# A change to a kernel

A Trainium2 kernel in raw Bass. Each change is traced through the code before it is run; then its result is given, and at the end why.

## The inputs

From the reference program:

~~~python
kernel_name = 'mk_adaln_d2_jaxref_r8_c8bb19'
~~~

The reference program's inputs, by name, type and shape:

~~~text
L0_attn_x: float32 [8, 512, 128]
L0_attn_w_qkv: float32 [128, 384]
L0_attn_w_proj: float32 [128, 128]
L0_attn_b_proj: float32 [128]
L0_ffn_gate_w: float32 [8, 128]
L0_ffn_expert_gate: float32 [8, 352, 128]
L0_ffn_expert_up: float32 [8, 352, 128]
L0_ffn_expert_down: float32 [8, 128, 352]
L0_ffn_shared_gate: float32 [352, 128]
L0_ffn_shared_up: float32 [352, 128]
L0_ffn_shared_down: float32 [128, 352]
L0_c: float32 [8, 128]
L0_wmod: float32 [128, 768]
L1_attn_w_qkv: float32 [128, 384]
L1_attn_w_proj: float32 [128, 128]
L1_attn_q_gamma: float32 [8]
L1_attn_q_beta: float32 [8]
L1_attn_k_gamma: float32 [8]
L1_attn_k_beta: float32 [8]
L1_ffn_wqkv: float32 [2, 128, 1536]
L1_ffn_q_scale: float32 [2, 64]
L1_ffn_k_scale: float32 [2, 64]
L1_ffn_wo: float32 [2, 512, 128]
L1_ffn_ln_g: float32 [2, 128]
L1_ffn_ln_b: float32 [2, 128]
L1_ffn_w1: float32 [2, 128, 682]
L1_ffn_b1: float32 [2, 682]
L1_ffn_w2: float32 [2, 341, 128]
L1_ffn_b2: float32 [2, 128]
L1_c: float32 [8, 128]
L1_wmod: float32 [128, 768]
~~~

## The kernel

This version passes the check below. Parts that the changes do not touch are left out, as marked.

~~~python
import numpy as np
import concourse.bass as bass
from concourse import mybir
from contextlib import ExitStack
F32 = mybir.dt.float32
BF16 = mybir.dt.bfloat16
U32 = mybir.dt.uint32
ALU = mybir.AluOpType
ACT = mybir.ActivationFunctionType
AX = mybir.AxisListType
B, S, C = 8, 512, 128
SLOTS = 2
NT = S // 128
H, DH = 16, 8
GRP = 4
NG = H // GRP
E, HID = 8, 352
CH = [128, 128, 96]
LH, LD, WIN = 8, 64, 64
DEPTH = 2
GH = 341
GC = [128, 128, 85]
MASKED = -1e30
TERMS = 6
KR = TERMS * DH
MR = KR + 3
HALF = 64
RING = 8
TURN = (2, 3, 0, 1)
def columns(sizes):
    at, out = 0, {}
    for name, n in sizes:
        out[name] = (at, at + n)
        at += n
    return out, at
CONST_SIZES = [("ident", 128), ("center", 128), ("center8", 128), ("inv", 1), ("blk16", H),
               ("iota8", E), ("cos", S), ("sin", S), ("xa", NT * LD),
               ("xb", NT * LD), ("xai", NT * LD), ("xbi", NT * LD)]
SEL_SIZES = [("h", 2 * 128), ("ident", 128), ("mask", 192)]
ATT_SIZES = [("q0", 128), ("qr0", 128), ("k0", 128), ("kr0", 128), ("v0", 128), ("qT1", 128),
             ("kT1", 128), ("v1", 128), ("p0", 128), ("p1", 128)]
MOE_SIZES = [("gate", E), ("g", (E + 1) * HID), ("u", (E + 1) * HID), ("d", (E + 1) * 3 * 128)]
QKV = 4 * 128
FFN_ONE = [("q", QKV), ("k", QKV), ("v", QKV), ("wo", 4 * 128),
           ("w1", 2 * GH), ("w2", 3 * 128)]
VEC_SIZES = [("bproj", 1), ("qg", 1), ("qb", 1), ("kg", 1), ("kb", 1)] + [
    (f"{n}{d}", w) for d in range(DEPTH)
    for n, w in (("qs", LD), ("qsr", LD), ("ks", LD), ("ksr", LD), ("lg", 1), ("lb", 1), ("b1", 6), ("b2", 1))]
FFN_SIZES = [(f"{n}{d}", w) for d in range(DEPTH) for n, w in FFN_ONE]
CC, NC_ = columns(CONST_SIZES)
AC, NA_ = columns(ATT_SIZES)
MC, NM_ = columns(MOE_SIZES)
FC, NF_ = columns(FFN_SIZES)
VC, NV_ = columns(VEC_SIZES)
SC, NS_ = columns(SEL_SIZES)
def constants():
# ... lines 57 to 62 left out
    t["blk16"] = np.tile(np.eye(H), (DH, 1)) / DH
    t["iota8"] = np.tile(np.arange(E), (128, 1))
# ... lines 65 to 77 left out
    two = lambda a, b: np.concatenate([a, b]).reshape(LD, NT, 128).transpose(2, 1, 0).reshape(128, NT * LD)
# ... lines 79 to 96 left out
def schedule(only_head):
# ... lines 98 to 106 left out
    def normalised(l, u):
        return [[(k, 2 * l + 1, u)] for k in ("lc", "ls", "lb")]
    def way_out(l):
        return [[("ot", l, 1, NG - 1)], [("ob", l, 1)], [("y", l, 1)]] + normalised(l, 1)
# ... lines 111 to 123 left out
    def feed_forward(d, u):
        return [("wo", d, u)] + [(k, 4 + d, u) for k in ("lc", "ls", "lb")] + \
            [(k, d, u, c) for k in ("fg", "fa") for c in range(3)] + [("f2", d, u)]
# ... lines 127 to 164 left out
    if only_head:
        end = order = head
    where, count, turn, k, both = {}, [0, 0], 0, 0, True
    before = {}
    for step in order:
# ... lines 170 to 181 left out
def adaln_kernel(nc, x, consts, sel, ones, att_w, moe_w, ffn_w, vec, cT, wmod, out):
    ctx = ExitStack()
    with ctx:
        def sb(name, shape, dt=F32):
            return ctx.enter_context(nc.sbuf_tensor(name, shape, dt))
        sems = []
        def sem(name):
            s = ctx.enter_context(nc.semaphore(name))
            sems.append(s)
            return s
        banks = ctx.enter_context(nc.psum_tensor("banks", [128, 8, 512], F32))
        bank = [banks[:, i, :] for i in range(8)]
# ... lines 194 to 202 left out
        def K(n):
            return cst[:, CC[n][0]:CC[n][1]]
        def AW(n):
            return aw[:, AC[n][0]:AC[n][1]]
        def MW(n):
            return mw[:, MC[n][0]:MC[n][1]]
        def FW(n, d):
            return fw[:, FC[f"{n}{d}"][0]:FC[f"{n}{d}"][1]]
        def V_(n):
            return vc[:, VC[n][0]:VC[n][1]]
        def MOD(l, j, u):
            return modu[:, 7 * l + j, u:u + 1]
        def SEL(n):
            return selb[:, SC[n][0]:SC[n][1]]
# ... lines 217 to 219 left out
        X = [sb(f"X{u}", [128, S]) for u in range(SLOTS)]
        Hh = [sb(f"H{u}", [128, S]) for u in range(SLOTS)]
        G = [sb(f"G{u}", [128, S]) for u in range(SLOTS)]
        SH = [sb(f"SH{u}", [128, S]) for u in range(SLOTS)]
        XC = [sb(f"XC{u}", [128, S]) for u in range(SLOTS)]
        SQ = [sb(f"SQ{u}", [128, S]) for u in range(SLOTS)]
# ... lines 226 to 231 left out
        ARENA = 20480
        ar = sb("stage_memory", [128, ARENA])
        cur = [0]
        def part(n):
            a = cur[0]
            cur[0] += n
            assert cur[0] <= ARENA, cur[0]
            return ar[:, a:a + n]
# ... lines 240 to 243 left out
        PTB = 8
# ... lines 245 to 257 left out
        def piece(u, i, j):
            return parts[u][i][:, 2 - j if i else j, :]
# ... lines 260 to 266 left out
        def small(n):
            a = g_at[0]
            g_at[0] += NT * n
            return [G[u][:, a:a + NT * n].rearrange("p (t e) -> p t e", t=NT) for u in range(SLOTS)]
# ... lines 271 to 299 left out
        scr = nc.dram_tensor("scr_parts", (2, SLOTS, 2, TERMS, DH, H * S), BF16, kind="Internal").ap()
        scr_c = nc.dram_tensor("scr_comb", (SLOTS, E, S), F32, kind="Internal").ap()
# ... lines 302 to 310 left out
        with nc.Block() as block:
            @block.sync
            def _(sp):
                for dst, src in ((selt, sel), (ct, cT), (wm, wmod.rearrange("l p n -> p l n")), (vc[:, :], vec),
                                 (cst[:, :], consts), (aw[:, :], att_w), (mw[:, :], moe_w), (fw[:, :], ffn_w)):
                    sp.dma_start(dst, src).then_inc(s_load, 16)
                sp.wait_ge(s_load, 16 * 8)
            @block.gpsimd
            def _(pool):
                nc.gpsimd.memset(mhalf[:, :], -0.5).then_inc(s_pool0, 1)
                nc.gpsimd.memset(mod[:, :, B:], 0.0).then_inc(s_pool0, 1)
                for u in range(SLOTS):
                    nc.gpsimd.memset(SH[u][:, :], 0.0).then_inc(s_pool0, 1)
            @block.scalar
            def _(act):
                act.wait_ge(s_load, 16 * 8)
                nc.scalar.activation(ct, ct, ACT.Silu).then_inc(s_act0, 1)
            @block.tensor
            def _(pe):
                pe.wait_ge(s_load, 16 * 8)
                pe.wait_ge(s_act0, 1)
                for l in range(2):
                    for j in range(6):
                        nc.tensor.matmul(bank[0][:, (6 * l + j) * B:(6 * l + j + 1) * B],
                                         wm[:, l, j * C:(j + 1) * C], ct[:, l * B:(l + 1) * B],
                                         start=True, stop=True).then_inc(s_pe0, 1)
                for i, n in enumerate(("qT1", "kT1")):
                    nc.tensor.matmul(bank[1][:, i * 128:(i + 1) * 128], AW(n), K("center8"),
                                     start=True, stop=True).then_inc(s_pe0, 1)
            @block.vector
            def _(dve):
                done = [0]
                def step(ins):
                    done[0] += 1
                    ins.then_inc(s_dve0, 1)
                    dve.wait_ge(s_dve0, done[0])
# ... lines 347 to 379 left out
        ones_rd = sem("ones_rd")
        a_mm = sem("a_mm"); a_mx = sem("a_mx"); m_spl = sem("m_spl"); m_row = sem("m_row")
        s_mm = sem("s_mm"); e_done = sem("e_done"); pv_done = sem("pv_done"); o_raw = sem("o_raw"); o_clear = sem("o_clear")
        x_att = sem("x_att")
# ... lines 384 to 404 left out
        NU = SLOTS * NG
        LNS = 6
        NW = SLOTS * NT * 2
        def early(steps, k):
            n = 2 if steps and steps[0][0] == "a" else 0
            return steps[n:] if k == 2 else steps[k:k + 1] if n else []
        def item(d, u, i):
            return (d * SLOTS + u) * 8 + i
        def tile_of(i):
            return ("k", "q")[i // 4], i % 4
        def row_of(s):
            t, hh = divmod(s, GRP)
            return hh * NT + t
        def a_count(l, n, s):
            return l * NU * 16 + (n - 2 * l) * 16 + s
        def program(turn, only_head):
            start, att_steps, moe_steps, lp_steps, lw_steps, end_steps, STEP, bank6_steps = schedule(only_head)
            def read(engine, *name):
                _, b, n = STEP[name]
                engine.wait_ge(step_read[b], n + 1)
            def ln_n(i, u):
                return 0 if only_head else (i * SLOTS + u - 1) % (LNS * SLOTS)
            def at_n(l, u):
                return 0 if only_head else (l * SLOTS + u - 1) % (2 * SLOTS)
            def split_n(l, u):
                return 0 if only_head else at_n(l, u) - 1
            def of_turn(a, ahead):
                return a[:, 0:1] if only_head else a[:, ahead:][:, bass.ds(turn, 1)]
            with nc.Block() as block:
                @block.sync
                def _(sp):
                    def tokens_in(u, ahead):
                        sp.dma_start(xin[u], of_turn(xv[u], ahead)).then_inc(x_in[u], 16)
                    def parts_out(l, u):
                        for i in range(2):
                            sp.wait_ge(sp_done, at_n(l, u) * 2 + i + 1)
                            for r, terms in ((0, 3), (3, 2), (5, 1)):
                                a = 3 - terms if i else 0
                                sp.dma_start(scr[l, u, i, r:r + terms, :, :].rearrange("j d (h t) -> (d h) j t", h=H),
                                             parts[u][i][:, a:a + terms, :]).then_inc(st_wr[u], 16)
                    def rows_of_ones(l):
                        if l:
                            sp.wait_ge(mo_dn, 27)
                        for half in range(2):
                            row = HALF * half + KR
                            sp.dma_start(kst32[row:row + 3, :], ones).then_inc(ones_rd, 16)
                    def stack(l, n):
                        u, g = divmod(n, NG)
                        if g == 0 and (l or u):
                            sp.wait_ge(st_wr[u], 96 * (l + u))
                        for half in range(2):
                            a = (GRP * g + 2 * half) * S
                            for i, st in enumerate((qst, kst)):
                                sp.dma_start(st[HALF * half:HALF * half + KR, n, :, :].rearrange("r h t -> r (h t)"),
                                             scr[l, u, i, :, :, a:a + 2 * S].rearrange("j d x -> (j d) x")) \
                                    .then_inc(st_rd[n], 16)
                    def maximum_rows(l, n):
                        sp.wait_ge(m_spl, l * NU + n + 1)
                        for j in range(3):
                            sp.dma_start(qst[KR + j:128:HALF, n, :, :].rearrange("p h (t c) -> p (h t) c", t=NT),
                                         m3[n % 2][:, j, :]).then_inc(m_row, 16)
                    def expert_weights(u, es):
                        for e in es:
                            m = u * E + e
                            if m >= 4:
                                sp.wait_ge(hx_ready, m - 3)
                            sp.dma_start(cb[m % 4], scr_c[u, e, :].partition_broadcast(128)).then_inc(cb_rd[m % 4], 16)
                    def weights_out(u):
                        read(sp, "c", u)
                        sp.dma_start(scr_c[u, :, :], cbT[u][0:E, :]).then_inc(cb_wr, 16)
                        sp.wait_ge(cb_wr, 16 * (u + 1))
                    def attention(l):
                        if l:
                            parts_out(l, 0)
                        rows_of_ones(l)
                        for n in range(NG):
                            stack(l, n)
                            if l and n < E - 5:
                                expert_weights(1, range(5 + n, 6 + n))
                        for n in range(NU):
                            if 2 + l <= n and n + 2 - l < NU:
                                stack(l, n + 2 - l)
                            maximum_rows(l, n)
                            if n == 1 + l:
                                parts_out(l, 1)
                    def tokens_out(u):
                        read(sp, "o", u)
                        sp.dma_start(ov[u, :, bass.ds(turn, 1), :, :],
                                     G[u][:, :].rearrange("p (o t c) -> p o t c", o=1, t=NT)).then_inc(o_dma, 16)
                    if only_head:
                        tokens_in(0, 0)
                        parts_out(0, 0)
                        sp.wait_ge(st_wr[0], 96)
                        return
                    tokens_in(1, 0)
                    attention(0)
                    weights_out(0)
                    expert_weights(0, range(6))
                    weights_out(1)
                    expert_weights(0, range(6, E))
                    expert_weights(1, range(5))
                    attention(1)
                    sp.wait_ge(ln_h, ln_n(5, 0) + 1)
                    tokens_in(0, 1)
                    tokens_out(0)
                    parts_out(0, 0)
                    tokens_out(1)
                    sp.wait_ge(st_wr[0], 96 * 2)
                    sp.wait_ge(o_dma, 16 * SLOTS)
                @block.tensor
                def _(pe):
                    mm = nc.tensor.matmul
                    def to_rows(dst, u, k):
                        src = stp[u][:, :, :, :].rearrange("p t j k -> p (t j k)")
                        d = dst[0:3 * k, :].bitcast(BF16)
                        for t in range(NT):
                            r = nc.tensor.transpose(d[:, t * 128:(t + 1) * 128], src[:, t * 3 * k:(t + 1) * 3 * k], identb)
                        return r
                    def stack_loaded(l, n):
                        pe.wait_ge(st_rd[n], 4 * 16 * (l + 1))
                    def score_operands(n, s):
                        t, hh = divmod(s, GRP)
                        half, pair = divmod(hh, 2)
                        rows_q = slice(HALF * half, HALF * half + KR)
                        return qst[rows_q, n, pair, t * 128:(t + 1) * 128], kst[rows_q, n, pair, :]
                    def step(kind, *a):
                        if kind == "s":
                            return
                        _, b, n = STEP[(kind, *a)]
                        if n:
                            pe.wait_ge(step_read[b], n)
                        o = bank[6 + b]
                        u = a[0] if kind in ("hb", "a", "m") else a[1] if kind in ("p", "ot", "fg", "fa") else a[-1]
                        cols = lambda t: slice(t * 128, (t + 1) * 128)
                        if kind == "x":
                            pe.wait_ge(x_in[u], 16)
                            for t in range(NT):
                                r = nc.tensor.transpose(o[:, cols(t)], xin[u][:, 0, t, :], ident)
                        elif kind == "lc":
                            if a[0] == 0:
                                read(pe, "x", u)
                            elif a[0] < 4:
                                pe.wait_ge(*((x_att, u + 1), (x_moe, u + 1), (x_att, SLOTS + u + 1))[a[0] - 1])
                            else:
                                pe.wait_ge(sh_ready[u], 2 * (a[0] - 4) + 2)
                            r = mm(o[:, :], K("center"), (X if a[0] < 4 else SH)[u][:, :], start=True, stop=True)
                        elif kind == "ls":
                            pe.wait_ge(ln_sq, ln_n(a[0], u) + 1)
                            for t in range(NT):
                                r = mm(o[:, t:t + 1], SQ[u][:, cols(t)], K("inv"), start=True, stop=True)
                        elif kind == "lb":
                            pe.wait_ge(ln_rstd, ln_n(a[0], u) + 1)
                            for t in range(NT):
                                r = nc.tensor.transpose(o[:, cols(t)], rs[:, u, t:t + 1].to_broadcast([128, 128]), ident)
                        elif kind == "p":
                            l, _, i = a
                            pe.wait_ge(ln_h, ln_n(2 * l, u) + 1)
                            w = (AW("q0"), AW("qr0"), AW("k0"), AW("kr0"))[i] if l == 0 else wqc[:, i, :]
                            r = mm(o[:, :], w, Hh[u][:, :], start=True, stop=True)
                        elif kind == "v":
                            for t in range(NT):
                                r = mm(o[:, cols(t)], Hh[u][:, cols(t)], AW(f"v{a[0]}"), start=True, stop=True)
                        elif kind == "hs":
                            for i in range(2):
                                pe.wait_ge(at_sq, 2 * u + i + 1)
                                for t in range(NT):
                                    r = mm(o[:, (2 * t + i) * H:(2 * t + i + 1) * H], (SQ[u], G[u])[i][:, cols(t)],
                                           K("blk16"), start=True, stop=True)
                        elif kind == "hr":
                            pe.wait_ge(at_rs, u + 1)
                            r = to_rows(o, u, 2 * H)
                        elif kind == "hb":
                            read(pe, "hr", u)
                            r = mm(o[:, :], SEL("h")[0:6 * H, a[1] * 128:(a[1] + 1) * 128], rows[u][0:6 * H, :],
                                   start=True, stop=True)
                        elif kind == "a":
                            l, n, s = a
                            if s == 0:
                                stack_loaded(l, n)
                            r = mm(o[:, :], *score_operands(n, s), start=True, stop=True)
                        elif kind == "m":
                            l, n = a
                            if l and n < 2:
                                read(pe, "a", l, n, 15)
                            else:
                                pe.wait_ge(a_mx, a_count(l, n, 16))
                            r = nc.tensor.transpose(o[0:16, 0:128], mx[n % 2][:, :], ident)
                        elif kind == "ot":
                            l, _, g = a
                            pe.wait_ge(o_raw, l * NU + u * NG + g + 1)
                            for t in range(NT):
                                r = nc.tensor.transpose(o[:, cols(t)], raw[u][g][:, cols(t)], ident)
                        elif kind == "ob":
                            for g in range(NG):
                                read(pe, "ot", a[0], u, g)
                            for t in range(NT):
                                r = nc.tensor.transpose(o[:, cols(t)], SQ[u][:, cols(t)], ident)
                        elif kind == "y":
                            read(pe, "ob", a[0], u)
                            r = mm(o[:, :], AW(f"p{a[0]}"), raw[u][0], start=True, stop=True)
                        elif kind == "g":
                            pe.wait_ge(ln_h, ln_n(1, u) + 1)
                            for t in range(NT):
                                r = mm(o[:, t * E:(t + 1) * E], Hh[u][:, cols(t)], MW("gate"), start=True, stop=True)
                        elif kind == "c":
                            pe.wait_ge(gt_comb, u + 1)
                            for t in range(NT):
                                r = nc.tensor.transpose(o[0:E, cols(t)], comb[u][:, t, :], ident)
                        elif kind == "wo":
                            pe.wait_ge(l_o, (a[0] * NW + (u + 1) * 8) // 2)
                            for f in range(4):
                                r = mm(o[:, :], FW("wo", a[0])[:, f * 128:(f + 1) * 128], qk[u][:, f, :],
                                       start=(f == 0), stop=(f == 3))
                        elif kind in ("fg", "fa"):
                            d, _, c = a
                            pe.wait_ge(ln_h, ln_n(4 + d, u) + 1)
                            w = (kind == "fg") * GH + 128 * c
                            r = mm(o[0:GC[c], :], FW("w1", d)[:, w:w + GC[c]], G[u][:, :], start=True, stop=True)
                        elif kind == "f2":
                            for c in range(3):
                                read(pe, "fa", a[0], u, c)
                                r = mm(o[:, :], FW("w2", a[0])[0:GC[c], c * 128:(c + 1) * 128], gated[u][c][0:GC[c], :],
                                       start=(c == 0), stop=(c == 2))
                        elif kind == "o":
                            pe.wait_ge(x_last, u + 1)
                            for t in range(NT):
                                r = nc.tensor.transpose(o[:, cols(t)], X[u][:, cols(t)], ident)
                        r.then_inc(step_mm, 1)
                    def attention(l):
                        def score_for_max(n, s):
                            i = a_count(l, n, s)
                            if s == 0:
                                stack_loaded(l, n)
                            if i >= 3:
                                pe.wait_ge(a_mx, i - 2)
                            mm(bank[i % 3][:, :], *score_operands(n, s), start=True, stop=True).then_inc(a_mm, 1)
                        def score_minus_max(n, t, k):
                            half, pair = divmod(TURN[k], 2)
                            v = l * NU * 16 + n * 16 + t * GRP + k
                            if n == 0 and t == 0 and k == 0:
                                pe.wait_ge(ones_rd, 32 * (l + 1))
                            if t == 0 and k == 0:
                                pe.wait_ge(m_row, 48 * (l * NU + n + 1))
                            if v >= 3:
                                pe.wait_ge(e_done, v - 2)
                            rows_k = slice(HALF * half, HALF * half + MR)
                            mm(bank[(3, 4, 6)[v % 3]][:, :], kst[rows_k, n, pair, t * 128:(t + 1) * 128],
                               qst[rows_k, n, pair, :], start=True, stop=True).then_inc(s_mm, 1)
                        def weigh_values(n, t):
                            u, g = divmod(n, NG)
                            v = n * 16 + t * GRP
                            pe.wait_ge(e_done, l * NU * 16 + v + GRP)
                            if t == 0:
                                if l or u:
                                    read(pe, "v", l, u)
                                if n == 0:
                                    pe.wait_ge(o_clear, l + 1)
                                else:
                                    pe.wait_ge(o_raw, l * NU + n)
                            for k, hh in enumerate(TURN):
                                r = mm(bank[5][32 * hh:32 * hh + 16, :], vaug[u][:, t, GRP * g + hh, :],
                                       pt[(v + k) % PTB], start=(t == 0), stop=(t == NT - 1))
                            r.then_inc(pv_done, 1)
                        if l == 0:
                            step(*start[0])
                            for s in range(16):
                                score_for_max(0, s)
                                if s in (3, 7, 11):
                                    step(*start[s // 4 + 1])
                            step("m", 0, 0)
                            for s in range(16):
                                score_for_max(1, s)
                        else:
                            pe.wait_ge(mo_hd, 54)
                            pe.wait_ge(x_moe, SLOTS)
                            pe.wait_ge(step_read[0], bank6_steps["attention", 1])
                        for n in range(NU):
                            for t in range(NT):
                                for k in range(GRP):
                                    if n + 2 < NU and k < 2:
                                        score_for_max(n + 2, t * GRP + k)
                                    score_minus_max(n, t, k)
                                    if n + 2 < NU and k >= 2:
                                        score_for_max(n + 2, t * GRP + k)
                                    if k == 1:
                                        for st in att_steps[l].get((n, t), [])[0:1]:
                                            step(*st)
                                if t == 1 and n + 1 < NU:
                                    step("m", l, n + 1)
                                if t:
                                    weigh_values(n, t - 1)
                                elif n:
                                    weigh_values(n - 1, NT - 1)
                                for st in att_steps[l].get((n, t), [])[1:]:
                                    step(*st)
                        weigh_values(NU - 1, NT - 1)
                    def moe():
                        units = [(u, e, c) for u in slots for e in range(E + 1) for c in range(3)]
                        def down(m):
                            u, e, c = units[m]
                            pe.wait_ge(mo_hd, m + 1)
                            mm(bank[4 + u][:, :], MW("d")[0:CH[c], (3 * e + c) * 128:(3 * e + c + 1) * 128],
                               hd[u][m % 2][0:CH[c], :], start=(e == 0 and c == 0), stop=(e == E and c == 2)) \
                                .then_inc(mo_dn, 1)
                        pe.wait_ge(e_done, NU * 16)
                        pe.wait_ge(o_raw, NU)
                        pe.wait_ge(a_mx, NU * 16)
                        for m, (u, e, c) in enumerate(units):
                            p = 2 * (m % 2)
                            if m >= 2:
                                pe.wait_ge(mo_hd, m - 1)
                            w = e * HID + 128 * c
                            mm(bank[p][0:CH[c], :], MW("g")[:, w:w + CH[c]], Hh[u][:, :], start=True, stop=True) \
                                .then_inc(mo_g, 1)
                            for st in early(moe_steps.get(m, []), 0):
                                step(*st)
                            if e and c == 0:
                                pe.wait_ge(hx_ready, u * E + e)
                            src = hx[u][(e - 1) % 2] if e else Hh[u][:, :]
                            mm(bank[p + 1][0:CH[c], :], MW("u")[:, w:w + CH[c]], src, start=True, stop=True) \
                                .then_inc(mo_u, 1)
                            for st in early(moe_steps.get(m, []), 1):
                                step(*st)
                            if m:
                                down(m - 1)
                            for st in early(moe_steps.get(m, []), 2):
                                step(*st)
                        down(53)
                    def local_layer(d):
                        def turned(d, u, i):
                            m = item(d, u, i)
                            if tile_of(i)[0] == "k":
                                pe.wait_ge(f_kn, (d * SLOTS + u) * NT + i + 1)
                            else:
                                pe.wait_ge(f_ad, m + 1)
                            if m % 16 >= 2:
                                pe.wait_ge(f_ev, m - 1)
                            for f in range(4):
                                r = nc.tensor.transpose(bank[4 + m % 2][:, f * 128:(f + 1) * 128],
                                                        xs[m % 4][:, f * 128:(f + 1) * 128], ident)
                            r.then_inc(f_tr, 1)
                        for u in slots:
                            pe.wait_ge(sh_ready[u], 2 * d + 1)
                            if (d, u) == (0, 0):
                                pe.wait_ge(e_done, 2 * NU * 16)
                            if d and u == 0:
                                pe.wait_ge(l_ex, 4 * d * NW)
                                pe.wait_ge(l_ev, d * NW)
                                pe.wait_ge(l_o, d * NW // 2)
                            for i in range(8):
                                m = item(d, u, i)
                                n, t = tile_of(i)
                                if m % 16 >= 3:
                                    pe.wait_ge(f_sin, m - 2)
                                mm(bank[m % 16 % 3][:, :], SH[u][:, t * 128:(t + 1) * 128], FW(n, d),
                                   start=True, stop=True).then_inc(f_main, 1)
                                if i % 2:
                                    t = i // 2
                                    k = (d * SLOTS + u) * NT + t
                                    if u or t:
                                        pe.wait_ge(f_vc, k)
                                    mm(bank[3][:, :], SH[u][:, t * 128:(t + 1) * 128], FW("v", d),
                                       start=True, stop=True).then_inc(f_v, 1)
                                for st in lp_steps[d][u].get(i, []):
                                    step(*st)
                                if u or i >= 3:
                                    turned(d, *divmod(8 * u + i - 3, 8))
                        def scores(w):
                            u, t, hq = w // 8, w // 2 % 4, w % 2
                            lo = 0 if t else 64
                            if w == 0:
                                pe.wait_ge(f_sin, item(d, 1, 8))
                            if w == 1:
                                pe.wait_ge(f_vc, (d + 1) * SLOTS * NT)
                            if w % 8 == 0:
                                pe.wait_ge(f_ev, item(d, u, 8))
                            if w >= 2:
                                pe.wait_ge(l_ex, 4 * (d * NW + w - 1))
                            for par in range(2):
                                o = bank[2 * (w % 2) + par][:, 0:384].rearrange("p (j k) -> p j k", j=2)
                                mm(o[:, :, lo:192], identb, mask2[:, :, lo:192], start=True, stop=False)
                            for j in range(2):
                                for par in range(2):
                                    f, p = 2 * hq + j, 64 * par
                                    r = mm(bank[2 * (w % 2) + par][:, j * 192 + lo:j * 192 + 192],
                                           qk[u][p:p + 64, f, t * 128:(t + 1) * 128],
                                           qk[u][p:p + 64, 4 + f, t * 128 - 64 + lo:(t + 1) * 128],
                                           start=False, stop=(j == 1))
                            r.then_inc(l_s, 1)
                        def transposes(w):
                            t = w // 2 % 4
                            pe.wait_ge(l_p, d * NW + w + 1)
                            if w:
                                pe.wait_ge(l_ev, d * NW + w)
                            else:
                                pe.wait_ge(f_ev, item(d, 1, 8))
                            for par in range(2):
                                for j in range(2):
                                    a = (2 * par + j) * 128
                                    r = nc.tensor.transpose(bank[4][:, a:a + 128], pr[w % 3][:, par, j, 128:256], ident)
                                    if t:
                                        r = nc.tensor.transpose(bank[5][:, a:a + 128], pr[w % 3][:, par, j, 0:128], ident)
                            r.then_inc(l_tr, 1)
                        def values(w):
                            u, t, hq = w // 8, w // 2 % 4, w % 2
                            pe.wait_ge(l_ev, d * NW + w + 1)
                            if w == 0:
                                pe.wait_ge(step_read[0], bank6_steps["local", d])
                            elif hq == 0:
                                pe.wait_ge(l_o, (d * NW + w) // 2)
                            for j in range(2):
                                for first in ((True, False) if t else (True,)):
                                    for par in range(2):
                                        h, f, a = 4 * hq + 2 * j + par, 2 * hq + j, (2 * par + j) * 128
                                        o = bank[6][64 * par:64 * par + 64, f * 128:(f + 1) * 128]
                                        if first:
                                            r = mm(o, vv[u][:, t, h * LD:(h + 1) * LD], ptc[w % 2][:, a:a + 128],
                                                   start=True, stop=(t == 0))
                                        else:
                                            r = mm(o[:, 0:64], vv[u][:, t - 1, h * LD:(h + 1) * LD],
                                                   ptp[w % 2][:, a // 2:a // 2 + 64], start=False, stop=True)
                            r.then_inc(l_pv, 1)
                        turned(d, 1, 5)
                        scores(0)
                        turned(d, 1, 6)
                        scores(1)
                        turned(d, 1, 7)
                        for w in range(NW):
                            if w + 2 < NW:
                                scores(w + 2)
                            if w:
                                values(w - 1)
                            for st in lw_steps[d].get((w, 0), []):
                                step(*st)
                            transposes(w)
                            for st in lw_steps[d].get((w, 1), []):
                                step(*st)
                        values(NW - 1)
                    if not only_head:
                        attention(0)
                        moe()
                        attention(1)
                        for d in range(DEPTH):
                            local_layer(d)
                        pe.wait_ge(l_o, DEPTH * NW // 2)
                    for st in end_steps:
                        step(*st)
                @block.scalar
                def _(act):
                    fn = nc.scalar.activation
                    def step(kind, *a):
                        if kind == "s":
                            return split(*a)
                        k, b, _ = STEP[(kind, *a)]
                        o = bank[6 + b]
                        u = a[-1]
                        if kind == "x":
                            act.wait_ge(step_mm, k + 1)
                            fn(X[u][:, :], o[:, :], ACT.Copy).then_inc(step_read[b], 1)
                        elif kind == "lc":
                            act.wait_ge(step_mm, k + 1)
                            fn(SQ[u][:, :], o[:, :], ACT.Square).then_inc(ln_sq, 1)
                            fn(XC[u][:, :], o[:, :], ACT.Copy).then_inc(step_read[b], 1)
                        elif kind == "p" and a[0] == 1:
                            _, u, i = a
                            act.wait_ge(step_mm, k + 1)
                            fn((SQ[u], G[u])[i][:, :], o[:, :], ACT.Square).then_inc(at_sq, 1)
                            fn((qf, kf)[i][u], o[:, :], ACT.Copy).then_inc(step_read[b], 1)
                        elif kind == "v":
                            act.wait_ge(step_mm, k + 1)
                            act.wait_ge(vaug_one, at_n(a[0], u) + 1)
                            fn(vaug[u][:, :, :, 0:DH].rearrange("p t h c -> p (t h) c"),
                               o[:, :].rearrange("p (a c) -> p a c", c=DH), ACT.Copy).then_inc(step_read[b], 1)
                        elif kind == "hs":
                            read(act, "hs", u)
                            fn(st128[:, u, :], st128[:, u, :], ACT.Sqrt).then_inc(at_sd, 1)
                        elif kind == "hr":
                            n = 3 * H * (2 if kind == "hr" else 1)
                            act.wait_ge(step_mm, k + 1)
                            fn(rows[u][0:n, :], o[0:n, :].bitcast(BF16)[:, 0:S], ACT.Copy).then_inc(step_read[b], 1)
                        elif kind == "hb" and a[1] == 1:
                            split(1, a[0])
# ... lines 887 to 911 left out
                    def split(l, u, only=None):
                        for i in range(2) if only is None else (only,):
                            act.wait_ge(sp_hi, at_n(l, u) * 2 + i + 1)
                            fn(piece(u, i, 0), (qf, kf)[i][u], ACT.Copy).then_inc(sp_first, 1)
                            k = split_n(l, u) * 2 + i
                            act.wait_ge(sp_r, k + 1)
                            fn(piece(u, i, 1), rem[u], ACT.Copy).then_inc(sp_mid, 1)
                    def attention(l):
                        for n in range(NU):
                            for t in range(NT):
                                for hh in range(GRP):
                                    v = l * NU * 16 + n * 16 + t * GRP + hh
                                    act.wait_ge(s_mm, v + 1)
                                    if n * 16 + t * GRP + hh >= PTB:
                                        act.wait_ge(pv_done, (v - PTB) // GRP + 1)
                                    fn(pt[v % PTB], bank[(3, 4, 6)[v % 3]][:, :], ACT.Exp, scale=float(DH) ** -0.5) \
                                        .then_inc(e_done, 1)
# ... lines 929 to 936 left out
                    def evacuate(l, n):
                        u, g = divmod(n, NG)
                        act.wait_ge(pv_done, (l * NU + n + 1) * NT)
                        fn(raw[u][g], bank[5][:, :], ACT.Copy).then_inc(o_raw, 1)
                    def moe():
                        for m in range(SLOTS * (E + 1) * 3):
                            c, u = CH[m % 3], m // 27
                            act.wait_ge(mo_g, m + 1)
                            if m >= 2:
                                act.wait_ge(mo_hd, m - 1)
                            fn(sl[u][m % 2][0:c, :], bank[2 * (m % 2)][0:c, :], ACT.Silu).then_inc(mo_sl, 1)
                            for st in moe_steps.get(m, []):
                                step(*st)
                    def local_layer(d):
                        def norms(u, i):
                            m = item(d, u, i)
                            n, t = tile_of(i)
                            a = nrm[:, u, n == "q", t, :]
                            act.wait_ge(f_ss, m + 1)
                            fn(a, a, ACT.Sqrt).then_inc(f_rt, 1)
                        def laid(u, i):
                            m = item(d, u, i)
                            n, t = tile_of(i)
                            act.wait_ge(f_tr, m + 1)
                            a = 4 * (n == "k")
                            fn(qk[u][:, a:a + 4, t * 128:(t + 1) * 128],
                               bank[4 + m % 2][:, :].rearrange("p (f t) -> p f t", f=4), ACT.Copy).then_inc(f_ev, 1)
# ... lines 964 to 986 left out
                        def transposed(w):
                            t = w // 2 % 4
                            act.wait_ge(l_tr, d * NW + w + 1)
                            if w >= 2:
                                act.wait_ge(l_pv, d * NW + w - 1)
                            if t:
                                fn(ptp[w % 2][:, 0:256].rearrange("p (h q) -> p h q", h=4),
                                   bank[5][:, :].rearrange("p (h q) -> p h q", h=4)[:, :, 0:64], ACT.Copy).then_inc(l_evp, 1)
                            fn(ptc[w % 2], bank[4][:, :], ACT.Copy).then_inc(l_ev, 1)
                        def output(w):
                            u, t = w // 8, w // 2 % 4
                            act.wait_ge(l_pv, d * NW + w + 1)
                            fn(qk[u][:, 0:4, t * 128:(t + 1) * 128],
                               bank[6][:, :].rearrange("p (f t) -> p f t", f=4), ACT.Copy).then_inc(l_o, 1)
# ... lines 1001 to 1034 left out
                def _(dve):
                    tt, ts, stt = nc.vector.tensor_tensor, nc.vector.tensor_scalar, nc.vector.scalar_tensor_tensor
                    links = [0]
                    def link(ins):
                        links[0] += 1
                        ins.then_inc(dve_link, 1)
                        dve.wait_ge(dve_link, links[0])
                    def three_parts(u, k, done):
                        src = st128[:, u, 0:NT * k].rearrange("p (t k) -> p t k", t=NT)
                        r = strem[:, u, 0:NT * k].rearrange("p (t k) -> p t k", t=NT)
                        q = stp[u][:, :, :, :].rearrange("p t j k -> p (t j k)")[:, 0:NT * 3 * k] \
                            .rearrange("p (t j k) -> p t j k", t=NT, j=3)
                        link(nc.vector.tensor_copy(q[:, :, 0, :], src))
                        link(tt(r, src, q[:, :, 0, :], ALU.subtract))
                        link(nc.vector.tensor_copy(q[:, :, 1, :], r))
                        tt(q[:, :, 2, :], r, q[:, :, 1, :], ALU.subtract).then_inc(done, 1)
                    def split(l, u, only=None):
                        for i in range(2) if only is None else (only,):
                            k = at_n(l, u) * 2 + i
                            f = (qf, kf)[i][u]
                            m = split_n(l, u) * 2 + i
                            dve.wait_ge(sp_first, m + 1)
                            if i:
                                dve.wait_ge(sp_done, k)
                            tt(rem[u], f, piece(u, i, 0), ALU.subtract).then_inc(sp_r, 1)
                            dve.wait_ge(sp_mid, m + 1)
                            tt(piece(u, i, 2), rem[u], piece(u, i, 1), ALU.subtract).then_inc(sp_done, 1)
                    def step(kind, *a):
# ... lines 1063 to 1128 left out
                        elif kind == "ot":
                            _, u, g = a
                            dve.wait_ge(step_mm, k + 1)
                            p = o[:, :].rearrange("p (t h r) -> p t h r", t=NT, h=GRP)
                            d = st128[:, u, 0:NT * GRP].rearrange("p (t h) -> p t h", t=NT)
                            link(nc.vector.reciprocal(d, p[:, :, :, DH]))
                            tt(SQ[u][:, :].rearrange("p (t h e) -> p t h e", t=NT, h=H)[:, :, GRP * g:GRP * g + GRP, :],
                               p[:, :, :, 0:DH], d.unsqueeze(3).to_broadcast([128, NT, GRP, DH]), ALU.mult) \
                                .then_inc(step_read[b], 1)
                        elif kind == "y":
# ... lines 1139 to 1185 left out
                    def shift(u):
                        nc.vector.tensor_copy(SH[u][0:64, :], Hh[u][0:64, :])
                        nc.vector.tensor_copy(SH[u][64:128, 1:S], Hh[u][64:128, 0:S - 1]).then_inc(sh_ready[u], 1)
                    def attention(l):
                        def maxima(n, steps):
                            for s in steps:
                                i = a_count(l, n, s)
                                dve.wait_ge(a_mm, i + 1)
                                c = row_of(s)
                                nc.vector.tensor_reduce(mx[n % 2][:, c:c + 1], bank[i % 3][:, :], axis=AX.X,
                                                        op=ALU.max).then_inc(a_mx, 1)
                        if l:
                            dve.wait_ge(x_moe, SLOTS)
# ... lines 1199 to 1220 left out
                        def residual(u):
                            dve.wait_ge(mo_dn, 27 * (u + 1))
                            stt(X[u][:, :], bank[4 + u][:, :], MOD(0, 5, u), X[u][:, :], ALU.mult, ALU.add) \
                                .then_inc(x_moe, 1)
# ... lines 1225 to 1246 left out
                        def sines(u, i):
                            m = item(d, u, i)
                            n, t = tile_of(i)
                            dve.wait_ge(f_cp, m + 1)
                            if m % 16 >= 4:
                                dve.wait_ge(f_tr, m - 3)
                            b = tab[:, d, 2 * (n == "k") + 1, t, :].rearrange("p (s e) -> p s e", s=2) \
                                .unsqueeze(1).to_broadcast([128, LH, 2, LD // 2])
                            tt(halves(xs[m % 4]), halves(bank[m % 16 % 3][:, :])[:, :, ::-1, :], b, ALU.mult).then_inc(f_sin, 1)
                        def squared_norms(u, i):
                            m = item(d, u, i)
                            n, t = tile_of(i)
                            dve.wait_ge(f_sq, m + 1)
                            a = nrm[:, u, n == "q", t, :]
                            link(nc.vector.tensor_reduce(a, by_head(sqr[m % 2]), axis=AX.X, op=ALU.add))
                            ts(a, a, 1e-24, None, ALU.max).then_inc(f_ss, 1)
                        def rotated(u, i):
                            m = item(d, u, i)
                            n, t = tile_of(i)
                            dve.wait_ge(f_cos, m + 1)
                            dve.wait_ge(f_sin, m + 1)
                            tt(xs[m % 4], xs[m % 4], xt[m % 2], ALU.add).then_inc(f_ad, 1)
                            a = nrm[:, u, n == "q", t, :]
                            dve.wait_ge(f_rt, m + 1)
                            nc.vector.reciprocal(a, a).then_inc(f_rn, 1)
# ... lines 1272 to 1296 left out
                        def normalise(w):
                            t = w // 2 % 4
                            lo = 64 if t else 128
                            dve.wait_ge(l_ex, 4 * (d * NW + w + 1))
                            link(nc.vector.reciprocal(lrec[w % 3][:, :, :], lsum[w % 3][:, :, :]))
                            for par in range(2):
                                for j in range(2):
                                    p = pr[w % 3][:, par, j, lo:256]
                                    r = ts(p, p, lrec[w % 3][:, par, j:j + 1], None, ALU.mult)
                            r.then_inc(l_p, 1)
# ... lines 1307 to 1318 left out
                    def modulation(u, ahead):
                        nc.vector.tensor_copy(modu[:, :, u:u + 1].rearrange("p k o -> p o k"),
                                              of_turn(modv[:, :, :, u], ahead)).then_inc(mod_ready, 1)
# ... lines 1322 to 1337 left out
                    def norm_step(i, u):
                        read(pool, "ls", i, u)
                        tt(rs[:, u, :], ve[:, u, :], mhalf[:, :], ALU.pow).then_inc(ln_rstd, 1)
                    def cosines(d, u, i):
                        m = item(d, u, i)
                        n, t = tile_of(i)
                        pool.wait_ge(f_cp, m + 1)
                        if m % 16 >= 2:
                            pool.wait_ge(f_ad, m - 1)
                        heads = lambda a: a.rearrange("p (h e) -> p h e", h=LH)
                        tt(heads(xt[m % 2]), heads(raw2[m % 2]),
                           tab[:, d, 2 * (n == "k"), t, :].unsqueeze(1).to_broadcast([128, LH, LD]), ALU.mult) \
                            .then_inc(f_cos, 1)
                    def unit_keys(d, u, i):
                        m = item(d, u, i)
                        pool.wait_ge(f_ad, m + 1)
                        pool.wait_ge(f_rn, m + 1)
                        k = xs[m % 4].rearrange("p (h e) -> p h e", h=LH)
                        tt(k, k, nrm[:, u, 0, i, :].unsqueeze(2).to_broadcast([128, LH, LD]), ALU.mult).then_inc(f_kn, 1)
                    def value_tile(l, u):
                        nc.gpsimd.memset(vaug[u], 0.0).then_inc(zeroed, 1)
                        pool.wait_ge(zeroed, at_n(l, u) + 1)
                        nc.gpsimd.memset(vaug[u][:, :, :, DH:DH + 1], 1.0).then_inc(vaug_one, 1)
                    def scaled(m):
                        u, e = divmod(m, E)
                        pool.wait_ge(cb_rd[m % 4], 16 * (m // 4 + 1))
                        if e >= 2:
                            pool.wait_ge(mo_u, u * 27 + 3 * e)
                        tt(hx[u][e % 2], Hh[u][:, :], cb[m % 4], ALU.mult).then_inc(hx_ready, 1)
                    def head():
                        norm_step(0, 0)
                        if not only_head:
                            pool.wait_ge(l_pv, DEPTH * NW)
                        value_tile(0, 0)
# ... lines 1372 to 1417 left out
            nc.all_engine_barrier()
        program(None, True)
        with nc.Fori(0, B // SLOTS) as turn:
            program(turn, False)
def lay_out(v):
    f = {k: np.asarray(a) for k, a in v.items()}
    def pad(a, rows):
        out = np.zeros((rows,) + a.shape[1:], a.dtype)
        out[:a.shape[0]] = a
        return out
    def swapped(w, width):
        return np.roll(w.reshape(w.shape[0], -1, width), width // 2, axis=2).reshape(w.shape)
    def by_dim(w):
        return w.reshape(-1, H, DH).transpose(0, 2, 1).reshape(w.shape)
# ... lines 1432 to 1449 left out
    for d in range(DEPTH):
# ... lines 1451 to 1456 left out
        for n, src in (("qs", "q_scale"), ("ks", "k_scale")):
            a = f["L1_ffn_" + src][d]
            vec[f"{n}{d}"] = np.tile(a, (128, 1))
            vec[f"{n}r{d}"] = np.tile(np.roll(a, LD // 2), (128, 1))
# ... lines 1461 to 1474 left out
def kernel(**inputs):
    import concourse.bacc as bacc
    from concourse.bass_utils import run_bass_kernel_spmd
    nc = bacc.Bacc("TRN2", target_bir_lowering=False, num_devices=1)
    arrays, args = {}, []
    for name, a in lay_out(inputs).items():
        a = np.ascontiguousarray(a)
        arrays[f"in_{name}"] = a
        args.append(nc.dram_tensor(f"in_{name}", a.shape, mybir.dt.from_np(a.dtype), kind="ExternalInput").ap())
    args.append(nc.dram_tensor("out", (B, S, C), F32, kind="ExternalOutput").ap())
    adaln_kernel(nc, *args)
    return run_bass_kernel_spmd(nc, [arrays], core_ids=[0]).results[0]["out"]
~~~

## The check

Each version is built for the chip and then run in the instruction-level simulator with its race detector on. The run must end, and the outputs must be finite and agree with the reference within bounds. A version can fail by a data race, a semaphore race, a deadlock, NaN or inf, wrong values, a read of memory that it has not written, or a refusal by the build. The simulator fills memory that was never written with NaN and refuses most reads of bytes that still belong to an earlier tile.

## Change 1, to the kernel above

~~~diff
--- before.py
+++ after.py
@@ -638,6 +638,10 @@
                             if i >= 3:
                                 pe.wait_ge(a_mx, i - 2)
                             mm(bank[i % 3][:, :], *score_operands(n, s), start=True, stop=True).then_inc(a_mm, 1)
+                        def score_unread(n, t, k):
+                            if (n, t, k) == (NU - 2, 0, 0):
+                                pe.wait_ge(a_mx, a_count(l, NU, 0))
+                            mm(bank[k // 2][:, :], *score_operands(n, t * GRP + k), start=True, stop=True)
                         def score_minus_max(n, t, k):
                             half, pair = divmod(TURN[k], 2)
                             v = l * NU * 16 + n * 16 + t * GRP + k
@@ -683,6 +687,8 @@
                                 for k in range(GRP):
                                     if n + 2 < NU and k < 2:
                                         score_for_max(n + 2, t * GRP + k)
+                                    if n + 2 >= NU:
+                                        score_unread(n, t, k)
                                     score_minus_max(n, t, k)
                                     if n + 2 < NU and k >= 2:
                                         score_for_max(n + 2, t * GRP + k)
~~~

### Trace

1. Hunk 1 adds `score_unread(n, t, k)` on TensorE. It has one wait on `a_mx` at (NU-2, 0, 0), then a matmul into `bank[k // 2]` (banks 0 and 1) from `score_operands(n, t * GRP + k)`, with no increment. Hunk 2 calls it when `n + 2 >= NU`, before `score_minus_max(n, t, k)`. It touches `qst`, `kst` and PSUM banks 0 and 1. No allocation changes.

2. Trips. NG = 16 // 4 = 4 and NU = 2 * 4 = 8, so the calls run for n = 6 and 7, with t 0..3 and k 0..3: 32 per layer. k = 0, 1 write bank 0; k = 2, 3 write bank 1. The index t * 4 + k is at most 15. For (6,0,0), `divmod(0, 4)` gives t = 0, hh = 0, hence rows 0:48, pair 0. For (7,3,3), hh = 3 gives half 1, pair 1, rows 64:112.

3. Legality: the shape is that of `score_for_max`, with 48 contraction rows at partition 0 or 64, 128 stationary columns and 512 fp32 outputs. By the Trainium skill's PSUM page one output must fit a 2 KiB bank; 512 fp32 values fill exactly one. `start=True` clears bits in that bank only.

4. Does the wait ask for a reachable value? `a_count(l, n, s)` is l * 128 + (n - 2 * l) * 16 + s. For l = 0, n = 8 gives 128; for l = 1 it gives 128 + 96 = 224. In layer 0, maxima for n = 0..7 give 128 increments. In layer 1 the maxima of n < 2 are "a" steps, as `if l and n < 2: read(pe, "a", l, n, 15)` shows, leaving 6 * 16 = 96. Both values are the exact totals already used by step "m" at n = 7, `a_count(l, 7, 16)`.

5. Could the wait hang? The last `score_for_max(7, 15)` is issued at (5, 3, 3), before (6, 0, 0). The old code waits for the same total at (6, 1), through `step("m", l, 7)`. Only the TensorE work of (6, 0) now falls behind it. In the middle trip (5,0,0), `score_for_max(7, 0)` waits for all but two earlier maxima, and s = 2 waits for all of them before `score_minus_max(5,0,2)`, so a near-identical demand is met there. A hang would need vector code to place maxima of n = 7 behind a step whose TensorE work now falls behind the wait. That order is in omitted lines; `maxima` itself waits only on `a_mm`. Nothing printed forms a cycle.

6. Does a bank 0 or 1 read overlap the new writes? The printed readers in attention are `maxima`, from `bank[i % 3]`. The wait orders all of them before the first unread matmul, and `a_mx` is attached to the reduction itself. Exponentials use banks 3, 4 and 6, values use bank 5, and steps use `bank[6 + b]`. No reader of the new results exists.

7. What follows on these banks? Layer 0 goes to `moe`, whose TensorE matmuls overwrite banks 0 and 1 with `start=True`; ScalarE reads only after `mo_g`. Layer 1 goes to `local_layer`, which writes `bank[m % 16 % 3]` and signals `f_main`. The Trainium skill's TensorE page says matmuls start and complete in program order, so an unread write cannot land after these, nor after the increments they carry. Stale accumulation bits do not matter because each next group begins with `start=True`.

8. Are the operands written? `stack_loaded(l, 6)` and `stack_loaded(l, 7)` ran in `score_for_max(n, 0)` at n = 4 and n = 5. The same rows 0:48 and 64:112 were loaded there.

9. Can a DMA overwrite them under the new reads? `maximum_rows` writes rows KR + j, 48..50 and 112..114, outside the operands. `rows_of_ones` writes the same row numbers. The stacks for n = 6 and 7 are loaded once per layer. Layer 1 rewrites them only far into attention(1), after `rows_of_ones(1)` has waited `mo_dn` 27, itself later on TensorE than the last unread matmul. Within (7, 3) the new matmul reads all four key blocks, where the old code then read only block 3; still no printed writer reaches `kst` in that interval. The next turn is behind `nc.all_engine_barrier()`.

10. Do counts shift? The new matmul carries no increment, so `s_mm`, `a_mm` and `step_mm` are unchanged. In-order completion keeps `s_mm` truthful.

11. Forecast: the riskiest access is the first write to bank 0 at (6, 0, 0) against the last maxima; `pe.wait_ge(a_mx, a_count(l, NU, 0))` closes it. The remaining doubt is the unseen vector order of step 5. The results are discarded and the added work only occupies the array, so the version is expected to pass.

Verdict before the run: it passes the check (chance of passing: 90 in 100).

### Result

The version passed the check. It also gave the right result on a Trainium2 chip.

## Why change 1 passed

A near version failed with a data race:

~~~text
PsumBankConflict: PSUM bank conflict (core 0): PE WRITE(banks) and the earlier PE WRITE(banks) both use PSUM bank 0, partitions 0-31, and nothing orders them: the earlier instruction is PE instruction #410 and engine PE is only synchronized with PE instructions through #405. PSUM collision: two Tensor Engine matmuls from different row tiles (stationary operands at SBUF partitions 0 and 64, tiling mode 64x128) write the same PSUM bank quadrant (partitions 0-127 and 0-127) without ordering. The PE array runs different row tiles of one tiling mode concurrently; on trn2 this is NRT error 1004 (PSUM_COLLISION) at 4 or more fp32 columns per matmul and silently wrong sums at 1-2 columns.
[cut]
~~~

From that version to this one:

~~~diff
--- before.py
+++ after.py
@@ -642,5 +642,5 @@
                             if (n, t, k) == (NU - 2, 0, 0):
                                 pe.wait_ge(a_mx, a_count(l, NU, 0))
-                            mm(bank[k % 3][:, :], *score_operands(n, t * GRP + k), start=True, stop=True)
+                            mm(bank[k // 2][:, :], *score_operands(n, t * GRP + k), start=True, stop=True)
                         def score_minus_max(n, t, k):
                             half, pair = divmod(TURN[k], 2)
~~~

The change could most easily break between two TensorE writes into one bank. `score_operands` puts hh = 0 and 1 on stationary rows 0:48 and hh = 2 and 3 on rows 64:112, which are different row tiles.

The new matmuls carry no increment, and `score_unread` waits only once, before the first of them; the `e_done` waits between them cover TensorE's work only up to earlier scores. `bank[k // 2]` gives bank 0 only k = 0 and 1 (half 0) and bank 1 only k = 2 and 3 (half 1), so each bank sees one row tile throughout.

The near version's `bank[k % 3]` put k = 0 and k = 3 both into bank 0, from partitions 0 and 64. That is the message's conflict; the pair is likely k = 0, then k = 3 of the same t. Before that k = 3 write, the latest `e_done` wait is the one of `score_minus_max` at k = 2. It asks for v0 + 2 - 2 = v0 (v0 being v at k = 0), so it covers only scores issued before the k = 0 write.

The rule stands in the message and on the Trainium skill's PSUM page, and the two agree.

Older writes to banks 0 and 1, from either half, are closed by `pe.wait_ge(a_mx, a_count(l, NU, 0))`, 128 or 224. In `score_for_max` the row tiles do mix in a bank, but `pe.wait_ge(a_mx, i - 2)` orders each write after the reduction of the bank's previous one.

The trace in hindsight. The forecast was right, but the trace never tested the risk that the near version met. Step 2 wrote down the bank and row facts that decide it and drew nothing from them. Step 6 looked only for readers. Step 7 relied on matmul completion order, which does not answer the PSUM page's row-tile rule, and step 11 named only the maxima.

Step 5 is false in "s = 2 waits for all of them before `score_minus_max(5,0,2)`": for k >= 2 `score_for_max` is issued after `score_minus_max`. Its wait is for 114 - 2 = 112. Step 5 is also false in "Only the TensorE work of (6, 0) now falls behind it": `step("m", l, 7)` comes after the k loop of (6, 1), so the scores of (6, 1), and any step issued at its k = 1, now fall behind the wait too.

Step 5's doubt about the unseen vector order rested on left-out lines; the pass settles it for the simulated run, and the correct chip result shows that run ended.

To carry over. When matmuls without a semaphore are added on operands at partitions 0 and 64, list the row tile and tiling mode of every write per PSUM bank quadrant, and find a completion wait or an explicit drain wherever two different row tiles of one tiling mode share a bank quadrant.
